# A change to a kernel

A Trainium2 kernel in raw Bass. Each change is traced through the code before it is run; then its result is given, and at the end why.

## The inputs

From the reference program:

~~~python
kernel_name = 'mk_decoder_preln_d2_seqx_r8_7ea5e7'
~~~

The reference program's inputs, by name, type and shape:

~~~text
x: float32 [32, 128, 128]
ctx_1024: float32 [32, 128, 128]
mask_1x1xSxS2_fk0: float32 [1, 1, 128, 128]
L0_attn_w_qkv: float32 [384, 128]
L0_attn_w_out: float32 [128, 128]
L0_xattn_Wo: float32 [128, 128]
L0_ffn_gate_kernel: float32 [128, 16]
L0_ffn_gate_bias: float32 [16]
L0_ffn_w_gate: float32 [16, 128, 64]
L0_ffn_w_up: float32 [16, 128, 64]
L0_ffn_w_down: float32 [16, 64, 128]
L0_ffn_sw_gate: float32 [128, 128]
L0_ffn_sw_up: float32 [128, 128]
L0_ffn_sw_down: float32 [128, 128]
L1_attn_Wq: float32 [128, 128]
L1_attn_Wk: float32 [128, 128]
L1_attn_Wv: float32 [128, 128]
L1_attn_Wo: float32 [128, 128]
L1_xattn_Wq: float32 [128, 128]
L1_xattn_Wk: float32 [128, 128]
L1_xattn_Wv: float32 [128, 128]
L1_xattn_Wo: float32 [128, 128]
L1_xattn_bo: float32 [128]
L1_ffn_gate: float32 [128, 8]
L1_ffn_experts_w1: float32 [8, 128, 512]
L1_ffn_experts_w2: float32 [8, 512, 128]
L1_ffn_experts_w3: float32 [8, 128, 512]
~~~

## The kernel

This version passes the check below. Parts that the changes do not touch are left out, as marked.

~~~python
from contextlib import ExitStack
import numpy as np
import concourse.bass as bass
from concourse import mybir
F32 = mybir.dt.float32
BF16 = mybir.dt.bfloat16
I32 = mybir.dt.int32
ALU = mybir.AluOpType
ACT = mybir.ActivationFunctionType
AX = mybir.AxisListType
B, S, D = 32, 128, 128
H, HD = 16, 8
# ... lines 13 to 15 left out
UH = 8
UE = {0: UH, 1: UH, 4: 6}
UN = GB * H // UH
# ... lines 19 to 52 left out
PER_GROUP = {
# ... lines 54 to 80 left out
    "s":      (UN, UN, 0, UN, UN, 0, 0),
    "sm":     (0, 0, 0, 0, UN, 0, 0),
    "negm":   (UN, UN, 0, 0, UN, 0, 0),
    "t":      (UN, UN, 0, UN, UN, 0, 0),
    "eb":     (0, 0, 0, 0, UN, 0, 0),
    "e":      (UN, UN, 0, 0, UN, 0, 0),
    "pt":     (UN, UN, 0, 0, UN, 0, 0),
    "pte":    (UN, UN, 0, 0, UN, 0, 0),
    "pv":     (UN, UN, 0, UN, UN, 0, 0),
# ... lines 90 to 121 left out
def decoder(nc, x, ctx, mask, w_qkv, w_out, x0_wo, gate1, bias1, w_gate1, w_up1, w_down1, s_gate1,
            s_up1, s_down1, l_wq, l_wk, l_wv, l_wo, m_wq, m_wk, m_wv, m_wo, m_bo, gate2, e_w1, e_w2,
            e_w3, ident, causal, tri, sel1, before_t, starts, steps, dests, padding, out):
    with ExitStack() as stack:
# ... lines 126 to 158 left out
        s_s = semaphore("s")
        s_sm = semaphore("sm")
        s_negm = semaphore("negm")
        s_t = semaphore("t")
# ... lines 163 to 166 left out
        s_pv = semaphore("pv")
# ... lines 168 to 171 left out
        s_on = semaphore("on")
# ... lines 173 to 213 left out
        def at(name, st, g, k):
            rate = PER_GROUP[name]
            value = STARTS.get(name, 0) + NG * sum(rate[:st]) + rate[st] * g + k
            return max(value, 0) if isinstance(value, int) else value
# ... lines 218 to 252 left out
        work = sb("work", [128, 9 * UW])
# ... lines 254 to 490 left out
        def _(pool):
# ... lines 492 to 502 left out
            def values(st, g, p):
                pool.wait_ge(s_ctx, at("ctx", st, g, 16))
                pool.wait_ge(s_pv, at("pv", st, g - 1, 0))
# ... lines 506 to 544 left out
            for st in range(ADD):
# ... lines 546 to 550 left out
                def body(g, p, first, last):
# ... lines 552 to 557 left out
                    if st == MASKX:
                        for t in range(UN):
# ... lines 560 to 574 left out
        def _(act):
# ... lines 576 to 634 left out
            def copy_out(st, g, b):
                act.wait_ge(s_pv, at("pv", st, g, 2 * b + 2))
                act.activation(OT[:, b % 2, :], back[:, :], ACT.Copy).then_inc(s_ot, 1)
            def slot(st, g, p, t, first, last, flush):
                if st != LINEAR:
                    if t >= 2:
                        if not flush:
                            copy_turned(st, g, t - 2)
                    elif not first:
                        copy_turned(st, g - 1, t + UN - 2)
                if t % 2 == 0:
                    if t >= 4 and not flush:
                        copy_out(st, g, (t - 4) // 2)
                    elif t < 4 and not first:
                        copy_out(st, g - 1, (t + UN - 4) // 2)
                if st == MASKX and not flush:
                    shifted_exponential(st, g, t)
                if st != LINEAR and not flush:
                    exponential(st, g, t)
                if not last and not flush:
# ... lines 655 to 659 left out
            def attention(st):
                for k in range(6):
                    front_part(st, 0, 0, k)
                def body(g, p, first, last):
                    for t in range(UN):
# ... lines 665 to 735 left out
        def _(pe):
# ... lines 737 to 775 left out
                    pe.matmul(front[:, :], w, xT[:, p, :], start=True, stop=True).then_inc(s_q, 1)
                if k == 3 and st != CROSS:
                    if st == LINEAR:
                        pe.wait_ge(s_phi, at("phi", st, g, 2))
                    else:
                        pe.wait_ge(s_qr, at("qr", st, g, 1))
                    w = {SELF: wT[:, WK, :], LINEAR: wT[:, LK, :], MASKX: wm[:, MK, :]}[st]
                    pe.matmul(front[:, :], w, (xT if own else cT)[:, p, :], start=True, stop=True).then_inc(s_k, 1)
                if k == 5 and st != CROSS:
                    if st == LINEAR:
                        pe.wait_ge(s_phi, at("phi", st, g, 4))
                    else:
                        pe.wait_ge(s_kr, at("kr", st, g, 1))
                    if tail:
                        pe.wait_ge(s_oTe, at("oTe", st, g - 2, 1))
                    w = {SELF: wT[:, WV, :], LINEAR: wT[:, LV, :], MASKX: wm[:, MV, :]}[st]
                    for b in range(GB):
                        m = pe.matmul(front[:, b * D:(b + 1) * D], (xT if own else cT)[:, p, b * S:(b + 1) * S], w, start=True, stop=True)
                    m.then_inc(s_v, 1)
            def scores(st, g, p, t):
                if t == 0:
                    pe.wait_ge(s_spread, at("spread", st, g, 64))
                if st == MASKX:
                    pe.wait_ge(s_sm, at("sm", st, g, t - 1))
                else:
                    pe.wait_ge(s_t, at("t", st, g, t - 1))
                b, u = t // 2, t % 2
                cols = slice(b * S, (b + 1) * S)
                for q in range(UH // 2):
                    a = UH // 2 * u + q
                    m = pe.matmul(score[:, t % 2, q * 2 * S:(q + 1) * 2 * S], stacked[:, p, a, cols], spread[:, p, a, :, cols], start=True, stop=True)
                m.then_inc(s_s, 1)
            def turn(st, g, t):
                if st == MASKX:
                    pe.wait_ge(s_eb, at("eb", st, g, t + 1))
                pe.wait_ge(s_e, at("e", st, g, t + 1))
                pe.wait_ge(s_pte, at("pte", st, g, t))
                for h in range(UH):
                    m = pe.transpose(turned[:, h * S:(h + 1) * S], T[:, t % 4, h * S:(h + 1) * S], idf[:, :])
                m.then_inc(s_pt, 1)
            def weigh(st, g, p, t):
                b, u = t // 2, t % 2
                if st == LINEAR:
                    pe.wait_ge(s_t, at("t", st, g, t + 1))
                else:
                    pe.wait_ge(s_pte, at("pte", st, g, t + 1))
                if t == 0:
                    pe.wait_ge(s_ve, at("ve", st, g, 1))
                if u == 0:
                    pe.wait_ge(s_on, at("on", st, g, b))
                for i in range(UH):
                    h = UH * u + i
                    j, s = h % 4, h // 4
                    mov = T[:, t % 4, i * S:(i + 1) * S] if st == LINEAR else PT[:, t % 2, i * S:(i + 1) * S]
                    m = pe.matmul(back[32 * j:32 * j + HD + 1, s * S:(s + 1) * S], V[:, p, b, h, :], mov, start=True, stop=True)
                m.then_inc(s_pv, 1)
            def token_rows(st, g, b):
                pe.wait_ge(s_ot, at("ot", st, g, b + 1))
                for s in range(4):
                    m = pe.transpose(back[:, s * 128:(s + 1) * 128], OT[:, b % 2, s * S:(s + 1) * S], idf[:, :])
                m.then_inc(s_oq, 1)
            def out_rows(st, g, p, others):
                pe.wait_ge(s_on, at("on", st, g, GB))
                if others:
                    if st == CROSS:
                        pe.wait_ge(s_qr, at("qr", st, g + 2, 1))
                    elif st == LINEAR:
                        pe.wait_ge(s_phi, at("phi", st, g + 2, 4))
                    else:
                        pe.wait_ge(s_kr, at("kr", st, g + 2, 1))
                pe.wait_ge(s_xupd, at("xupd", st, g, 0))
                for b in range(GB):
                    m = pe.transpose(front[:, b * S:(b + 1) * S], O[:, p, b, :], idf[:, :])
                m.then_inc(s_oT, 1)
            def project(st, g, p, others):
                pe.wait_ge(s_oTe, at("oTe", st, g, 1))
                if others and st != CROSS:
                    pe.wait_ge(s_ve, at("ve", st, g + 2, 1))
                w = {SELF: wT[:, WOUT, :], CROSS: wT[:, XWO, :], LINEAR: wT[:, LO, :], MASKX: wm[:, MO, :]}[st]
                for b in range(GB):
# ... lines 856 to 863 stand in the diff
                    elif t < 5 and not first:
                        token_rows(st, g - 1, (t + UN - 5) // 2)
                if st != LINEAR:
                    if t >= 2:
                        if not flush:
                            turn(st, g, t - 2)
                    elif not first:
                        turn(st, g - 1, t + UN - 2)
                if not last and not flush:
                    for k in PARTS_AT[st].get(t, ()):
                        front_part(st, g + 1, 1 - p, k, not first)
                if t == 4 and not first:
                    out_rows(st, g - 1, 1 - p, not last)
                if t == 6 and not first:
                    project(st, g - 1, 1 - p, not last)
                if t >= 3:
                    if not flush:
                        weigh(st, g, p, t - 3)
                elif not first:
                    weigh(st, g - 1, 1 - p, t + UN - 3)
            def attention(st):
                if st > 0:
                    pe.wait_ge(s_xupd, at("xupd", st, 0, 0))
                if st == MASKX:
# ... lines 888 to 893 stand in the diff
                groups(pe, body)
                for t in range(7):
                    slot(st, NG, NG % 2, t, False, True, True)
            def experts(st):
                n = CHUNKS[st]
                def routing(g, p, k):
                    if k == 0:
                        pe.wait_ge(s_combTe, at("combTe", st, g, 0))
                        transposed_x(st, g, p)
                    if k == 1:
                        pe.wait_ge(s_xTe, at("xTe", st, g, 1))
                        for b in range(GB):
                            m = pe.matmul(front[:, b * NE[st]:(b + 1) * NE[st]], xT[:, p, b * S:(b + 1) * S], gw[st][:, :], start=True, stop=True)
                        m.then_inc(s_lg, 1)
                    if k == 2:
                        pe.wait_ge(s_comb, at("comb", st, g, 1))
                        for b in range(GB):
                            m = pe.transpose(front[:, :].bitcast(BF16)[:, b * S:(b + 1) * S], combp[:, b, :], idb[:, :])
                        m.then_inc(s_combT, 1)
                def chunk(g, p, c):
                    pg, pc = before(st, g, c)
                    cols = slice(c * 128, (c + 1) * 128)
                    pe.wait_ge(s_silu, at("silu", st, pg, pc + 1))
                    pe.matmul(score[:, 0, (c % 2) * GT:(c % 2 + 1) * GT], wg1[:, cols], xT[:, p, :], start=True, stop=True).then_inc(s_gate, 1)
                    pe.wait_ge(s_gu, at("gu", st, pg, pc + 1))
                    pe.matmul(score[:, 1, (c % 2) * GT:(c % 2 + 1) * GT], wu1[:, cols], xT[:, p, :], start=True, stop=True).then_inc(s_up, 1)
                    if c < C1:
                        if c == 0:
                            pe.wait_ge(s_combTe, at("combTe", st, g, 1))
                        pe.wait_ge(s_h, at("h", st, g, c - 1))
                        pe.matmul(turned[:, (c % 2) * GT:(c % 2 + 1) * GT], sel[:, c, :], combT[:, p, :], start=True, stop=True).then_inc(s_cw, 1)
                def down(g, c):
                    if c == C1:
                        pe.wait_ge(s_gu, at("gu", st, g, c + 1))
                        rows = gu
                    else:
                        pe.wait_ge(s_h, at("h", st, g, c + 1))
                        rows = hid
                    if c == 0:
                        pe.wait_ge(s_xupd, at("xupd", st, g, 0))
                    for b in range(GB):
                        m = pe.matmul(back[:, b * D:(b + 1) * D], rows[:, c % 2, b * S:(b + 1) * S], wd1[:, c, :],
                                      start=(c == 0 and b == 0), stop=(c == n - 1), skip_group_check=True)
                    m.then_inc(s_down, 1)
                pe.wait_ge(s_w1, 16 * W1_LOADS)
                pe.wait_ge(s_tab, 16 * 3)
                pe.wait_ge(s_xupd, at("xupd", st, 0, 0))
                for k in range(3):
                    routing(0, 0, k)
                ROUTE_AT = {1: 0, 3: 1, n - 1: 2}
                def body(g, p, first, last):
                    for c in range(n):
                        if c in ROUTE_AT and not last:
                            routing(g + 1, 1 - p, ROUTE_AT[c])
                        if c == 0 and not first:
                            down(g - 1, n - 1)
                        chunk(g, p, c)
                        if c >= 1:
                            down(g, c - 1)
                groups(pe, body)
                down(NG - 1, n - 1)
            def route():
                st = ROUTE
                def logits(g, p):
                    pe.wait_ge(s_xTe, at("xTe", st, g, 1))
                    for b in range(GB):
                        m = pe.matmul(back[:, b * E2:(b + 1) * E2], xT[:, p, b * S:(b + 1) * S], gw[st][:, :], start=True, stop=True)
                    m.then_inc(s_lg, 1)
                def places(g, p):
                    pe.wait_ge(s_chosen, at("chosen", st, g, 1))
                    ch = chosen[:, p, :].rearrange("p (b e) -> p b e", b=GB)
                    for b in range(GB + 1):
                        if b < GB:
                            m = pe.matmul(score[:, 0, b * E2:(b + 1) * E2], earlier[:, 0, :], ch[:, b, :], start=True, stop=(b == 0))
                        for a in range(b):
                            m = pe.matmul(score[:, 0, b * E2:(b + 1) * E2], earlier[:, 1, :], ch[:, a, :], start=(b == GB and a == 0), stop=(a == b - 1))
                    m.then_inc(s_place, 1)
                pe.wait_ge(s_xupd, at("xupd", st, 0, 0))
                transposed_x(st, 0, 0)
                def body(g, p, first, last):
# ... lines 974 to 1006 left out
                    col = column(t)
                    pe.wait_ge(s_rTe, t + 1)
                    if not isinstance(t, int) or t >= 2:
                        pe.wait_ge(s_tsilu, t - 1)
                    pe.matmul(score[:, 0, p * M2:(p + 1) * M2], xT[:, p, 0:S], wg2[:, bass.ds(col, M2)], start=True, stop=True).then_inc(s_tg, 1)
                    if not first:
                        turn_hidden(t - 1, 1 - p)
                    if not last:
                        turn_rows(t + 1, (q + 1) % QT)
                    if not isinstance(t, int) or t >= 2:
                        pe.wait_ge(s_thid, t - 1)
                    pe.matmul(score[:, 1, p * M2:(p + 1) * M2], xT[:, p, 0:S], wu2[:, bass.ds(col, M2)], start=True, stop=True).then_inc(s_tu, 1)
                    if not first:
                        down(t - 1, 1 - p, column(t - 1))
                tiles(pe, body)
                turn_hidden(TILES - 1, (TILES - 1) % 2)
                down(TILES - 1, (TILES - 1) % 2, column(TILES - 1))
            attention(SELF)
            attention(CROSS)
            experts(MOE)
            attention(LINEAR)
            attention(MASKX)
            route()
            routed_experts()
        @block.vector
        def _(dve):
            dve.memset(heavy[:, 0:2 * WE], 0.0).then_inc(s_zero, 1)
            dve.memset(back[:, :], 0.0).then_inc(s_zero, 1)
            dve.wait_ge(s_x0, 16)
            dve.sem_inc(s_xupd, 1)
            def rows(g):
                return X[:, bass.ds(g * GB, GB), :]
            def statistics(st, g, p):
                if st > SELF:
                    dve.wait_ge(s_xupd, at("xupd", st - 1, g, 1))
                xg = rows(g)
                dve.wait_ge(s_aggr, at("aggr", st, g, 0))
                for b in range(GB):
                    dve.bn_stats(stats[:, b, :], xg[:, b, :]).then_inc(s_stat, 1)
                dve.wait_ge(s_stat, at("stat", st, g, GB))
                settle(dve, "dve")
                for b in range(GB):
                    dve.bn_aggr(mv[:, p, b, :], stats[:, b, :]).then_inc(s_aggr, 1)
                dve.wait_ge(s_aggr, at("aggr", st, g, GB))
                dve.wait_ge(s_rstd, at("rstd", st, g, 0))
                dve.tensor_scalar(veps[:, :], mv[:, p, :, 1], LN_EPS, None, ALU.add).then_inc(s_veps, 1)
            def normalise(st, g, p):
                dve.wait_ge(s_rstd, at("rstd", st, g, 1))
                xg = rows(g)
                for b in range(GB):
                    dve.tensor_scalar(xn[:, p, b, :], xg[:, b, :], mv[:, p, b, 0:1], rstd[:, p, b:b + 1], ALU.subtract, ALU.mult).then_inc(s_xn, 1)
            def query_rest(st, g, rows):
                dve.wait_ge(s_qp, at("qp", st, g, 0))
                dve.wait_ge(s_qe, at("qe", st, g, 1))
                dve.tensor_tensor(rest[:, QRY, :], rows, parts[:, QRY, 0, :], ALU.subtract).then_inc(s_qr, 1)
            def key_rest(st, g, rows):
                dve.wait_ge(s_kp, at("kp", st, g, 0))
                dve.wait_ge(s_ke, at("ke", st, g, 1))
                dve.tensor_tensor(rest[:, KEY, :], rows, parts[:, KEY, 0, :], ALU.subtract).then_inc(s_kr, 1)
            def front_part(st, g, p, k):
                if k == 0 and st == CROSS:
                    key_rest(st, g, front[:, :])
                if k == 1 and st == CROSS:
                    query_rest(st, g, front[:, :])
                if k == 2 and st in (SELF, MASKX):
                    query_rest(st, g, front[:, :])
                if k == 3 and st in (SELF, MASKX):
                    key_rest(st, g, front[:, :])
                if k == 2 and st == LINEAR:
                    dve.wait_ge(s_phi, at("phi", st, g, 2))
                    dve.scalar_tensor_tensor(src[:, p, :], phi_e[:, :], 1.0, phi_r[:, :], ALU.min, ALU.add).then_inc(s_qf, 1)
                if k == 3 and st == LINEAR:
                    dve.wait_ge(s_phi, at("phi", st, g, 4))
                    dve.scalar_tensor_tensor(dense[:, p, :], phi_e[:, :], 1.0, phi_r[:, :], ALU.min, ALU.add).then_inc(s_kf, 1)
                    query_rest(st, g, src[:, p, :])
                if k == 4 and st == LINEAR:
                    key_rest(st, g, dense[:, p, :])
            def scores(st, g, t, between):
                dve.wait_ge(s_s, at("s", st, g, t + 1))
                sv = score[:, t % 2, :].rearrange("p (h k) -> p h k", h=UH)
# ... lines 1087 to 1092 stand in the diff
                    dve.scalar_tensor_tensor(tv, sv, SCALE, mneg[:, :].unsqueeze(1).broadcast_to([128, UH, S]), ALU.mult, ALU.add).then_inc(s_sm, 1)
                    between()
                    dve.wait_ge(s_sm, at("sm", st, g, t + 1))
                    dve.wait_ge(s_t, at("t", st, g, t - 1))
                    dve.wait_ge(s_eb, at("eb", st, g, t - 1))
                    dve.tensor_reduce(nm, tv, AX.X, ALU.max, negate=True).then_inc(s_negm, 1)
                else:
                    dve.tensor_reduce(nm, sv, AX.X, ALU.max, negate=True).then_inc(s_negm, 1)
                    between()
                    dve.wait_ge(s_negm, at("negm", st, g, t + 1))
                    dve.tensor_tensor(tv, sv, nm.unsqueeze(2).broadcast_to([128, UH, S]), ALU.add).then_inc(s_t, 1)
            def divide(st, g, p, b):
                dve.wait_ge(s_oq, at("oq", st, g, b + 1))
                ov = back[:, :].rearrange("p (h r) -> p h r", h=H)
                d = ov[:, :, HD]
                if st == LINEAR:
                    dve.tensor_scalar(den[:, :], d, DEN_EPS, None, ALU.add).then_inc(s_den, 1)
                    dve.wait_ge(s_den, at("den", st, g, b + 1))
                    d = den[:, :]
                dve.reciprocal(rden[:, :], d).then_inc(s_rden, 1)
                dve.wait_ge(s_rden, at("rden", st, g, b + 1))
                dve.tensor_tensor(O[:, p, b, :].rearrange("p (h d) -> p h d", d=HD), ov[:, :, 0:HD],
                                  rden[:, :].unsqueeze(2).broadcast_to([128, H, HD]), ALU.mult).then_inc(s_on, 1)
            def residual(st, g):
                xg = rows(g)
                if st == MASKX:
                    dve.tensor_tensor(xg, xg, bo[:, :].unsqueeze(1).broadcast_to([128, GB, D]), ALU.add).then_inc(s_bias, 1)
                    dve.wait_ge(s_bias, at("bias", st, g, 1))
                dve.wait_ge(s_y, at("y", st, g, 1))
                dve.tensor_tensor(xg, front[:, :].rearrange("p (b d) -> p b d", b=GB), xg, ALU.add).then_inc(s_xupd, 1)
            def slot(st, g, p, t, first, last, flush):
                def between():
                    if t == 0 and not flush and not last:
                        normalise(st, g + 1, 1 - p)
                    if t % 2 == 1:
                        if t >= 5 and not flush:
                            divide(st, g, p, (t - 5) // 2)
                        elif t < 5 and not first:
                            divide(st, g - 1, 1 - p, (t + UN - 5) // 2)
                    if t > 0 and not flush and not last:
                        for k in PARTS_AT[st].get(t - 1, ()):
                            front_part(st, g + 1, 1 - p, k)
                if flush:
                    between()
                else:
                    if t == 0 and not last:
                        statistics(st, g + 1, 1 - p)
                    scores(st, g, t, between)
                if t == 6 and not first:
                    residual(st, g - 1)
            def attention(st):
                if st == MASKX:
                    dve.tensor_scalar(mneg[:, :], mneg[:, :], -1.0, 1.0, ALU.mult, ALU.add).then_inc(s_mneg, 1)
                    dve.wait_ge(s_mneg, 1)
                    dve.tensor_scalar(mneg[:, :], mneg[:, :], MASKED, None, ALU.mult).then_inc(s_mneg, 1)
                    dve.wait_ge(s_mneg, 2)
                statistics(st, 0, 0)
                normalise(st, 0, 0)
                for k in range(5):
                    front_part(st, 0, 0, k)
                if st == SELF:
                    dve.wait_ge(s_x1, 16)
                def body(g, p, first, last):
                    for t in range(UN):
                        slot(st, g, p, t, first, last, False)
                groups(dve, body)
                for t in range(7):
                    slot(st, NG, NG % 2, t, False, True, True)
            def ranks(st, g, k, val, m, out_i):
                keep = {4: 2, 16: 4, 8: 2}[m]
                v3 = val.rearrange("p (b e) -> p b e", b=GB)
                def step(g, k, ins):
                    ins.then_inc(s_route, 1)
                    dve.wait_ge(s_route, at("route", st, g, k))
                shape = [128, GB, m, m]
                a = wide[:, 0:GB * m * m]
                bq = wide[:, 1024:1024 + GB * m * m]
                comp = v3.unsqueeze(2).broadcast_to(shape)
                cand = v3.unsqueeze(3).broadcast_to(shape)
                av = a.rearrange("p (b j i) -> p b j i", b=GB, j=m)
# ... lines 1173 to 1423 left out
~~~

## The check

Each version is built for the chip and then run in the instruction-level simulator with its race detector on. The run must end, and the outputs must be finite and agree with the reference within bounds. A version can fail by a data race, a semaphore race, a deadlock, NaN or inf, wrong values, a read of memory that it has not written, or a refusal by the build. The simulator fills memory that was never written with NaN and refuses most reads of bytes that still belong to an earlier tile.

## Change 1, to the kernel above

~~~diff
--- before.py
+++ after.py
@@ -856,8 +856,10 @@
                     m = pe.matmul(front[:, b * D:(b + 1) * D], OdT[:, p, b * S:(b + 1) * S], w, start=True, stop=True)
                 m.then_inc(s_y, 1)
             def slot(st, g, p, t, first, last, flush):
-                if not flush:
-                    scores(st, g, p, t)
+                if not flush and t + 1 < UN:
+                    scores(st, g, p, t + 1)
+                elif not flush and not last:
+                    scores(st, g + 1, 1 - p, 0)
                 if t % 2 == 1:
                     if t >= 5 and not flush:
                         token_rows(st, g, (t - 5) // 2)
@@ -888,6 +890,7 @@
                     pe.wait_ge(s_w1, 16 * W1_LOADS)
                 for k in range(6):
                     front_part(st, 0, 0, k, False)
+                scores(st, 0, 0, 0)
                 def body(g, p, first, last):
                     for t in range(UN):
                         slot(st, g, p, t, first, last, False)
@@ -1087,6 +1090,7 @@
                 tv = T[:, t % 4, :].rearrange("p (h k) -> p h k", h=UH)
                 nm = negm[:, t % 2, :]
                 if st == LINEAR:
+                    dve.wait_ge(s_pv, at("pv", st, g, t - 3))
                     dve.tensor_tensor(tv, sv, cm[:, :].unsqueeze(1).broadcast_to([128, UH, S]), ALU.mult).then_inc(s_t, 1)
                     between()
                 elif st == MASKX:
~~~

### Trace

1. The diff, in order.
 - PE `slot`: `scores(t)` becomes `scores(t + 1)`, and in the last unit of a group `scores(g + 1, 1 - p, 0)`. This touches `score[:, t % 2]`, `stacked`, `spread`, `s_s`, and waits on `s_spread`, `s_t` or `s_sm`.
 - PE `attention`: a new `scores(st, 0, 0, 0)` follows the opening front parts.
 - DVE `scores`, LINEAR: a new `s_pv` wait precedes the write of `T[:, t % 4]`.

2. Count. `front[:, b * D:(b + 1) * D]` in one 512-column bank suggests GB = 4, so UN = 4 * 16 / 8 = 8, which agrees with `t + UN - 5` and the seven flush slots. The prologue gives unit 0 of group 0; slots 0..6 give units 1..7; slot 7 gives unit 0 of the next group, absent when `last`. Flush slots give none. Each unit is issued once, in order, with the opposite parity for g + 1.

3. Is a score bank overwritten while DVE reads it? Unit t + 1 waits `at("t", g, t)`, so units 0..t-1 have been consumed. Its bank, (t + 1) % 2, last held unit t - 1. At slot 7 the wait is `at("t", g + 1, -1)`: units 0..6 of g, and bank 0 last held unit 6. MASKX uses `s_sm` with the same arithmetic, and its `scalar_tensor_tensor` is the sole printed reader of the bank. Closed by these waits.

4. Is T overwritten before PE reads it? In softmax stages unit t overwrites unit t - 4, which `turn` reads. `turn(t - 4)` is in PE slot t - 2, and `scores(t)` is now in slot t - 1, still later. The Trainium skill's TensorE page states that MATMULs complete in program order, so `s_s` covers the transpose. At the seam, unit 0 of g + 1 is issued in slot 7, after `turn(4)` in slot 6.

5. In LINEAR the reader is `weigh(t - 4)`, at the end of slot t - 1, now behind `scores(t)`. The old cover is lost. The new `dve.wait_ge(s_pv, at("pv", st, g, t - 3))` requires units 0..t-4. For t = 5 that is units 0 and 1, and slot 1 held unit 1. For t = 0 it is g's base minus 3, so units 0..4 of g - 1, and slot 0 held unit 4. In the first group it refers to CROSS totals already met. Exact.

6. Can DVE and PE block each other in a middle trip? PE slot 5 waits for DVE unit 4. In SELF and CROSS `between()` of slot 4 comes first: parts of PE slot 3, no divide. For PE slot 6, DVE slot 5 divides b = 0, fed by `token_rows` in PE slot 5, already issued. For LINEAR, DVE unit 5 needs `weigh(1)` in PE slot 4. No cycle.

7. Slot 1 needs DVE unit 0, whose `between()` runs `normalise` of g + 1 and waits `s_rstd`. ACT slot 0 needs `turn(g - 1, 6)` and pv count 6, both from PE slot 0. The producer of rstd is left out; it cannot sit behind `exponential(g, 0)`, since that would have blocked the softmax stages before.

8. Is `spread` of g + 1 ready at slot 7 without later PE work? PE slot 7 now stops ahead of `token_rows(1)`, which DVE slot 7's divide needs. A key or query split done in DVE slot 7 would therefore close a cycle. `PARTS_AT` is left out. Printed bounds: `out_rows` in slot 4 already waits for kr of g + 1 in SELF and MASKX, qr in CROSS and phi 4 in LINEAR; `project` in slot 6 waits for ve, except in CROSS. So SELF and MASKX splits are complete by PE slot 4. CROSS qr follows its key split. LINEAR part 4 lies at or before part 5, hence by slot 6; only placement exactly at 6 would put its key split in DVE slot 7. Nothing printed shows that placement.

9. Does the DMA or Pool side create the cycle? ACT slot 6 needs PE slot 6 only. The issuer of the spread DMAs and Pool's interleave are left out; the printed lines show no link from them to PE slot 7.

10. Are `stacked` and `spread` protected from the earlier readers? Reads of parity p now happen earlier, so a rewrite behind `s_s` has more room. In the prologue, parts 0..5 come first on PE and DVE issues its five parts before its body, so `s_spread` can reach 64. At stage starts the preceding waits on `s_xupd` stay in front.

11. Other users of PE order: `PT`, `OT`, `back`, `front` and `O` keep their own waits and relative order. `negm` in softmax is reused two units later, after `s_t`; MASKX waits on `s_t` and `s_eb`.

12. Forecast: the riskiest new access is LINEAR's T write against `weigh(t - 4)`, closed by the added `s_pv` wait. The residual doubt is a deadlock at slot 7 on `s_spread`, through lines not printed. A pass is the likelier result.

Verdict before the run: it passes the check (chance of passing: 77 in 100).

### Result

The version passed the check.

## Why change 1 passed

A near version failed with a data race:

~~~text
RaceCondition: Single-core race (core 0)
WRITE(work) without proper synchronization with prior op READ(work) which is PE instruction #3726, but this WRITE is only synchronized with PE instructions through #3725.
Prior Instruction I-6504 :  PE Matmult wait:S[s_on]>=64 out=[dt.float32@back_set:[[512, 9], [1, 128]]] in=[dt.float32@work_set:[[9216, 128], [1, 128]], dt.float32@V_set:[[1152, 128], [1, 9]]] start_tensor_calc=True stop_tensor_calc=True tile_size=(128, 32) tile_position=(0, 0) 
[cut]
~~~

From that version to this one:

~~~diff
--- before.py
+++ after.py
@@ -1091,4 +1091,5 @@
                 nm = negm[:, t % 2, :]
                 if st == LINEAR:
+                    dve.wait_ge(s_pv, at("pv", st, g, t - 3))
                     dve.tensor_tensor(tv, sv, cm[:, :].unsqueeze(1).broadcast_to([128, UH, S]), ALU.mult).then_inc(s_t, 1)
                     between()
~~~

The place most easily broken is T reuse in LINEAR. In PE `slot`, `weigh(st, g, p, t - 3)` comes last. In the passing kernel, unit 4's scores were issued in slot 4, after `weigh(0)` in slot 3. Matmuls complete in program order (the Trainium skill's TensorE page), so DVE's wait on `s_s` also covered the read of T slot 0. The change issues unit 4's scores at the head of slot 3, ahead of `weigh(0)`, so `s_s` no longer covers it. The added `dve.wait_ge(s_pv, at("pv", st, g, t - 3))` requires units 0 to t-4, exactly the old tenant of `T[:, t % 4]`.

The near version lacks only that line. Its message names a PE matmul reading `work`, 9 output rows by 128 columns, with `s_on>=64`. SELF and CROSS contribute 8 groups of 4 each, 64 in all, so this is LINEAR's `weigh` of unit 0, group 0, first head. The unnamed WRITE is likely DVE's `tensor_tensor` of unit 4 into T slot 0. It was synchronized only through #3725, one instruction short of the reader, #3726.

The softmax stages need no such wait: `turn(t - 4)` sits in slot t-2, still before the scores of unit t in slot t-1. Score banks stay guarded by `s_t` or `s_sm` at t-1. The rule comes from code and skill page together, and the message agrees.

On a chip. No chip run of this version is shown, and a pass in the simulator leaves that open.

The trace in hindsight. The forecast was right. Step 5 decided it: it found that the early scores drop the cover of `weigh(t - 4)` and that the added `s_pv` wait restores it with the exact count, the seam included. The group size in step 2 is confirmed by the message: a V row of 1152 is 2 * 4 * 16 * 9. Steps 7, 8 and 9 rested on left-out lines: the producer of `s_rstd`, `PARTS_AT`, and the issuer of the spread DMAs. The pass settles the doubt about a cycle at slot 7 on `s_spread` in the simulator, without showing where the parts are placed.

To carry over. When a producer matmul is issued one unit earlier on an in-order engine, list every earlier read that its semaphore used to cover, stage by stage. For each read it now precedes, check that the overwriting engine still has a wait that covers the read of the buffer's old tenant.
